# Pre-norm residual graph convolution with symmetric degree normalisation

A Trainium2 kernel in raw Bass, and a series of changes to it. Each change is traced through the code, then its result is given.

The kernel normalises and rectifies x, multiplies it by W on the tensor engine, and keeps the product in G as 32 row tiles. SP then streams the adjacency matrix, one 128-row tile at a time, through two buffers natural[0] and natural[1]. In the left pass ACT sums each tile's rows, Pool copies out the diagonal blocks and computes the degree scale, and DVE scales G and transposes blocks into two `at` slots that PE multiplies into four PSUM banks. Partial sums go to `acc`, and a right pass reloads the columns beyond the diagonal, adds the saved parts, and applies scale, bias, relu and residual before ACT stores the rows. Every order between engines comes from counted semaphores; T == 0 is mostly unrolled in Python and later T use register loops.

## The reference

~~~python
import numpy as np
import jax
import jax.numpy as jnp
def _softmax(x, axis=-1):
    return jax.nn.softmax(x, axis=axis)
def _gelu(x):
    return jax.nn.gelu(x, approximate=True)
def _silu(x):
    return jax.nn.silu(x)
def _sigmoid(x):
    return jax.nn.sigmoid(x)
def _layernorm(x, axis=-1, eps=1e-05):
    m = jnp.mean(x, axis=axis, keepdims=True)
    v = jnp.var(x, axis=axis, keepdims=True)
    return (x - m) / jnp.sqrt(v + eps)
def _scatter_add(tgt, idx, src, axis=0):
    return tgt.at[idx].add(src)
def _segment_sum(src, seg, n):
    return jax.ops.segment_sum(src, seg, n)
kernel_name = 'mk_adj_preln_d1_adj_r2_1dba7e'
def setup_inputs(seed: int=0):
    np.random.seed(seed)
    _w = jnp.asarray
    def _rec_inputs():
        import jax
        import jax.numpy as jnp
        _gk = jax.random.key(seed)
        x = -0.0002928 + 1 * jax.random.normal(jax.random.fold_in(_gk, 1), (4096, 256), jnp.float32)
        _a = jax.random.bernoulli(jax.random.fold_in(_gk, 2), 0.000488281, (4096, 4096))
        _a = jnp.logical_or(_a, jnp.swapaxes(_a, -1, -2))
        _a = jnp.logical_or(_a, jnp.eye(4096, dtype=bool))
        _af = _a.astype(jnp.float32)
        _af = _af * jax.random.uniform(jax.random.fold_in(_gk, 3), (4096, 4096), jnp.float32, 0.05, 1)
        adj = _af
        return (x, adj)
    x, adj = _rec_inputs()
    def _L0_gnn_setup():
        import jax, jax.numpy as jnp
        import numpy as np
        N = 4096
        DIN = 256
        DOUT = 256
        key = jax.random.key(seed)
        k1, k2, k3 = jax.random.split(key, 3)
        x = jax.random.normal(k1, (N, DIN), dtype=jnp.float32)
        adj = jax.random.uniform(k2, (N, N), dtype=jnp.float32)
        W = jax.random.normal(k3, (DIN, DOUT), dtype=jnp.float32) * (1.0 / np.sqrt(DIN))
        b = jnp.zeros((DOUT,), dtype=jnp.float32)
        return {'x': x, 'adj': adj, 'W': W, 'b': b}
    _L0_gnn_all = _L0_gnn_setup()
    _L0_gnn_in = {k: v for k, v in _L0_gnn_all.items() if k in ('W', 'b')}
    del _L0_gnn_all
    return {'x': x, 'adj': adj, 'L0_gnn_W': _L0_gnn_in['W'], 'L0_gnn_b': _L0_gnn_in['b']}
def reference(x, adj, L0_gnn_W, L0_gnn_b):
    import jax
    import jax.numpy as jnp
    def _L0_gnn_ref(x, adj, W, b):
        import jax, jax.numpy as jnp
        import numpy as np
        N = 4096
        DIN = 256
        DOUT = 256
        rowsum = adj.sum(axis=1)
        d_inv_sqrt = jnp.where(rowsum > 0, rowsum ** (-0.5), 0.0)
        normalized_adj = d_inv_sqrt[:, None] * adj * d_inv_sqrt[None, :]
        support = normalized_adj @ x
        out = support @ W + b
        return jax.nn.relu(out)
    h = jnp.maximum(_layernorm(x, axis=-1), 0.0)
    x = x + _L0_gnn_ref(h, adj, L0_gnn_W, L0_gnn_b)
    return x
_drawn_inputs = setup_inputs
def setup_inputs(seed=0):
    import zlib
    import numpy as np
    out = dict(_drawn_inputs(seed))
    spreads = {'L0_gnn_b': (0.0, 0.1)}
    factors = {}
    for name, (base, spread) in spreads.items():
        noise = np.random.default_rng([zlib.crc32(name.encode()), seed]).standard_normal(out[name].shape)
        drawn = base * np.exp(spread * noise) if base else spread * noise
        out[name] = jnp.asarray(drawn.astype(out[name].dtype))
    for name, factor in factors.items():
        out[name] = (out[name] * factor).astype(out[name].dtype)
    return out
~~~

## The kernel

This version passes the check below.

~~~python
from contextlib import ExitStack
import numpy as np
import concourse.bass as bass
from concourse import mybir
ALU = mybir.AluOpType
ACT = mybir.ActivationFunctionType
F32 = mybir.dt.float32
BF16 = mybir.dt.bfloat16
P = 128
QN = 4
R = 32
BANK = 512
DMA = 16
EPS = 1e-5
TINY = float(np.finfo(np.float32).tiny)
def at_least(eng, sem, value):
    if not isinstance(value, int) or value > 0:
        eng.wait_ge(sem, value)
def build(nc, x, adj, w, b, out):
    N, D = x.shape
    SPAN = N // QN
    NT = SPAN // R
    TG = 4
    NS = NT // TG
    GW = TG * R
    KD = D // P
    XP = 4
    XT = NT // XP
    adj_rows = adj.rearrange("(q t r) c -> t r q c", q=QN, r=R)
    x_rows = x.rearrange("(q t r) f -> q r t f", q=QN, r=R)
    out_rows = out.rearrange("(q t r) f -> t q r f", q=QN, r=R)
    def left_groups(T):
        return TG * (T * (T - 1) // 2 + T)
    def right_groups(T):
        return left_groups(NS) + TG * sum(NS - 1 - u for u in range(T))
    with ExitStack() as ctx:
        def sb(name, shape, dt=F32):
            return ctx.enter_context(nc.sbuf_tensor(name, shape, dt))
        def ps(name, shape):
            return ctx.enter_context(nc.psum_tensor(name, shape, F32))
        def sem(name):
            return ctx.enter_context(nc.semaphore(name))
        x_sb = sb("x_sb", [P, NT, D])
        w_sb = sb("w_sb", [P, KD, D])
        b_sb = sb("b_sb", [P, D])
        ident = sb("ident", [P, P])
        same_r = sb("same_r", [P, P])
        own_q = sb("own_q", [P, QN])
        minus_half = sb("minus_half", [P, XT])
        stats = sb("stats", [P, NT, 6])
        mean2 = sb("mean2", [P, XT])
        mean_dif = sb("mean_dif", [P, XT])
        mean_dif2 = sb("mean_dif2", [P, XT])
        m2 = sb("m2", [P, XT])
        m2_eps = sb("m2_eps", [P, XT])
        mean = sb("mean", [P, NT])
        var = sb("var", [P, NT])
        rstd = sb("rstd", [P, NT])
        xn = [sb(f"xn{e}", [P, D]) for e in range(2)]
        hT = [sb(f"hT{e}", [P, D]) for e in range(2)]
        natural = [sb(f"natural{e}", [P, QN, SPAN]) for e in range(2)]
        diag = [sb(f"diag{u}", [P, TG, QN, GW]) for u in range(2)]
        at = [sb(f"at{k}", [P, TG, P]) for k in range(2)]
        junk = sb("junk", [P, QN, SPAN], BF16)
        part_sum = sb("part_sum", [P, NT, QN])
        own_part = sb("own_part", [P, QN])
        row_sum = sb("row_sum", [P, 1])
        row_safe = [sb(f"row_safe{e}", [P, 1]) for e in range(2)]
        row_pos = [sb(f"row_pos{e}", [P, 1]) for e in range(2)]
        row_pow = sb("row_pow", [P, 1])
        d = sb("d", [P, NT])
        G = sb("G", [P, NT, D])
        acc = sb("acc", [P, NT - TG, D])
        total = sb("total", [P, D])
        biased = sb("biased", [P, D])
        result = [sb(f"result{e}", [P, D]) for e in range(2)]
        bank = ps("bank", [P, TG, BANK])
        ps_hT = [ps(f"ps_hT{e}", [P, BANK]) for e in range(2)]
        ps_sum = [ps(f"ps_sum{e}", [P, BANK]) for e in range(2)]
        x_landed = [sem(f"x_landed{c}") for c in range(XP)]
        w_landed = sem("w_landed")
        b_landed = sem("b_landed")
        consts_made = sem("consts_made")
        stats_step = sem("stats_step")
        var_ready = sem("var_ready")
        rstd_ready = sem("rstd_ready")
        xn_ready = sem("xn_ready")
        hT_made = sem("hT_made")
        hT_ready = sem("hT_ready")
        hw_made = sem("hw_made")
        hw_ready = sem("hw_ready")
        natural_landed = [sem(f"natural_landed{e}") for e in range(2)]
        natural_summed = sem("natural_summed")
        diag_copied = sem("diag_copied")
        sum_made = sem("sum_made")
        own_summed = sem("own_summed")
        sum_ready = sem("sum_ready")
        pow_done = sem("pow_done")
        d_ready = sem("d_ready")
        G_ready = sem("G_ready")
        at_ready = sem("at_ready")
        at_used = sem("at_used")
        acc_saved = sem("acc_saved")
        bank_taken = sem("bank_taken")
        biased_ready = sem("biased_ready")
        result_ready = sem("result_ready")
        stored = [sem(f"stored{e}") for e in range(2)]
        pool_step = sem("pool_step")
        block = ctx.enter_context(nc.Block())
        def pairs(eng, T):
            if T == 0:
                yield from range(2)
            else:
                with eng.Fori(0, 2) as h:
                    yield h
        def row(T, h, e):
            return TG * T + 2 * h + e
        @block.sync
        def _(sp):
            for c in range(XP):
                for q in range(QN):
                    sp.dma_start(x_sb[q * R:(q + 1) * R, c * XT:(c + 1) * XT, :],
                                 x_rows[q, :, c * XT:(c + 1) * XT, :]).then_inc(x_landed[c], DMA)
                if c == 0:
                    sp.dma_start(w_sb[:, :, :], w.rearrange("(k p) n -> p k n", p=P)).then_inc(w_landed, DMA)
                    sp.dma_start(b_sb[:, :], b.partition_broadcast(P)).then_inc(b_landed, DMA)
            def load(e, t, first):
                for q in range(QN):
                    sp.dma_start(natural[e][q * R:(q + 1) * R, :, first:SPAN],
                                 adj_rows[t, :, :, q * SPAN + first:(q + 1) * SPAN]).then_inc(
                                     natural_landed[e], DMA)
            for T in range(NS):
                for h in pairs(sp, T):
                    for e in range(2):
                        n = row(T, h, e)
                        if T >= 1:
                            before = left_groups(T - 1) + (3 + e) * (T - 1)
                            within = left_groups(T) + (1 + e) * T
                            sp.wait_ge(at_ready, h * (within - before) + before)
                        at_least(sp, natural_summed, n - 1)
                        at_least(sp, diag_copied, n - 1)
                        load(e, n, 0)
            for T in range(NS - 1):
                for h in pairs(sp, 1):
                    for e in range(2):
                        if T == 0:
                            before = left_groups(NS - 1) + (3 + e) * (NS - 1)
                            sp.wait_ge(natural_summed, NT)
                            sp.wait_ge(diag_copied, NT)
                        else:
                            before = right_groups(T - 1) + (3 + e) * (NS - T)
                        within = right_groups(T) + (1 + e) * (NS - 1 - T)
                        sp.wait_ge(at_ready, h * (within - before) + before)
                        load(e, row(T, h, e), GW * (T + 1))
        @block.scalar
        def _(act):
            for T in range(NS):
                for h in pairs(act, T):
                    for e in range(2):
                        n = row(T, h, e)
                        act.wait_ge(natural_landed[e], QN * DMA * (2 * T + h + 1))
                        at_least(act, natural_summed, n)
                        for q in range(QN):
                            last = nc.scalar.activation(junk[:, q, :], natural[e][:, q, :], ACT.Copy,
                                                        accum_out=part_sum[:, n, q:q + 1])
                        last.then_inc(natural_summed, 1)
                        if T >= 1:
                            act.wait_ge(at_used, left_groups(T) - TG + 2 * h + e + 1)
                            nc.scalar.copy(acc[:, n - TG, :], bank[:, 2 * h + e, 0:D]).then_inc(acc_saved, 1)
            def store(e, k, t):
                act.wait_ge(result_ready, k + 1)
                for q in range(QN):
                    act.dma_start(out_rows[t, q], result[e][q * R:(q + 1) * R, :]).then_inc(stored[e], DMA)
            for s in range(TG):
                store(s % 2, s, NT - TG + s)
            with act.Fori(0, (NT - TG) // 2) as i:
                for e in range(2):
                    store(e, TG + 2 * i + e, 2 * i + e)
            for e in range(2):
                act.wait_ge(stored[e], QN * DMA * (NT // 2))
        @block.gpsimd
        def _(pool):
            step = [0]
            def then(ins):
                step[0] += 1
                ins.then_inc(pool_step, 1)
                pool.wait_ge(pool_step, step[0])
            then(nc.gpsimd.memset(minus_half[:, :], -0.5))
            then(nc.gpsimd.memset(ident[:, :], 0.0))
            then(nc.gpsimd.memset(same_r[:, :], 0.0))
            then(nc.gpsimd.memset(own_q[:, :], 0.0))
            then(nc.gpsimd.affine_select(out=ident[:, :], in_=ident[:, :], compare_op=ALU.not_equal, fill=1.0,
                                         base=0, pattern=[[-1, P]], channel_multiplier=1))
            for q in range(QN):
                v = same_r[:, :].rearrange("p (a r) -> p a r", a=QN)
                then(nc.gpsimd.affine_select(out=v, in_=v, compare_op=ALU.not_equal, fill=1.0,
                                             base=-q * R, pattern=[[0, QN], [-1, R]], channel_multiplier=1))
                then(nc.gpsimd.memset(own_q[q * R:(q + 1) * R, q:q + 1], 1.0))
            pool.sem_inc(consts_made, 1)
            for c in range(XP):
                pool.wait_ge(var_ready, c + 1)
                nc.gpsimd.tensor_tensor(out=rstd[:, c * XT:(c + 1) * XT], in0=var[:, c * XT:(c + 1) * XT],
                                        in1=minus_half[:, :], op=ALU.pow).then_inc(rstd_ready, 1)
            for T in range(NS):
                for h in pairs(pool, T):
                    for e in range(2):
                        n = row(T, h, e)
                        pool.wait_ge(natural_landed[e], QN * DMA * (2 * T + h + 1))
                        if T >= 2:
                            pool.wait_ge(at_ready, left_groups(T - 1))
                        nc.gpsimd.tensor_copy(diag[T % 2][:, 2 * h + e],
                                              natural[e][:, :, T * GW:(T + 1) * GW]).then_inc(diag_copied, 1)
                        pool.wait_ge(sum_ready, n + 1)
                        nc.gpsimd.tensor_tensor(out=row_pow[:, :], in0=row_safe[e][:, :],
                                                in1=minus_half[:, 0:1], op=ALU.pow).then_inc(pow_done, 1)
                        pool.wait_ge(pow_done, n + 1)
                        nc.gpsimd.tensor_tensor(out=d[:, bass.ds(n, 1)], in0=row_pow[:, :],
                                                in1=row_pos[e][:, :], op=ALU.mult).then_inc(d_ready, 1)
        @block.vector
        def _(dve):
            stats_k = 0
            for c in range(XP):
                tiles = slice(c * XT, (c + 1) * XT)
                dve.wait_ge(x_landed[c], QN * DMA)
                with dve.Fori(c * XT, (c + 1) * XT) as t:
                    nc.vector.bn_stats(stats[:, t, :], x_sb[:, t, :]).then_inc(stats_step, 1)
                stats_k += XT
                dve.wait_ge(stats_step, stats_k)
                st = stats[:, tiles, :]
                nc.vector.tensor_tensor(out=mean2[:, :], in0=st[:, :, 1], in1=st[:, :, 4], op=ALU.add)
                nc.vector.tensor_tensor(out=mean_dif[:, :], in0=st[:, :, 1], in1=st[:, :, 4], op=ALU.subtract)
                nc.vector.tensor_tensor(out=m2[:, :], in0=st[:, :, 2], in1=st[:, :, 5],
                                        op=ALU.add).then_inc(stats_step, 1)
                stats_k += 1
                dve.wait_ge(stats_step, stats_k)
                nc.vector.tensor_scalar(mean[:, tiles], mean2[:, :], 0.5, None, ALU.mult)
                nc.vector.tensor_tensor(out=mean_dif2[:, :], in0=mean_dif[:, :], in1=mean_dif[:, :], op=ALU.mult)
                nc.vector.tensor_scalar(m2_eps[:, :], m2[:, :], 1.0 / D, EPS, ALU.mult,
                                        ALU.add).then_inc(stats_step, 1)
                stats_k += 1
                dve.wait_ge(stats_step, stats_k)
                nc.vector.scalar_tensor_tensor(out=var[:, tiles], in0=mean_dif2[:, :], scalar=0.25,
                                               in1=m2_eps[:, :], op0=ALU.mult, op1=ALU.add).then_inc(var_ready, 1)
            def normalise(i):
                for e in range(2):
                    t = 2 * i + e
                    at_least(dve, hT_made, t - 1)
                    nc.vector.tensor_scalar(xn[e][:, :], x_sb[:, t, :], mean[:, bass.ds(t, 1)],
                                            rstd[:, bass.ds(t, 1)], ALU.subtract, ALU.mult).then_inc(xn_ready, 1)
            def rectify(i):
                for e in range(2):
                    t = 2 * i + e
                    dve.wait_ge(hT_made, t + 1)
                    at_least(dve, hw_made, t - 1)
                    nc.vector.tensor_scalar(hT[e][:, :], ps_hT[e][:, 0:D], 0.0, None,
                                            ALU.max).then_inc(hT_ready, 1)
            def take_hw(i):
                for e in range(2):
                    t = 2 * i + e
                    dve.wait_ge(hw_made, t + 1)
                    nc.vector.tensor_copy(G[:, t, :], bank[:, e, 0:D]).then_inc(hw_ready, 1)
            dve.wait_ge(rstd_ready, XP)
            normalise(0)
            rectify(0)
            normalise(1)
            take_hw(0)
            with dve.Fori(1, NT // 2 - 1) as i:
                rectify(i)
                normalise(i + 1)
                take_hw(i)
            rectify(NT // 2 - 1)
            take_hw(NT // 2 - 1)
            def move(k, slot, src):
                at_least(dve, at_used, k - 1)
                nc.vector.transpose(at[slot][:, :, :].rearrange("p t (q r) -> p q t r", q=QN),
                                    src.rearrange("p q (t c) -> p q t c", c=R)).then_inc(at_ready, 1)
            def finish(e, k, t, used, summed):
                nc.vector.scalar_tensor_tensor(out=biased[:, :], in0=summed, scalar=d[:, bass.ds(t, 1)],
                                               in1=b_sb[:, :], op0=ALU.mult, op1=ALU.add).then_inc(biased_ready, 1)
                dve.wait_ge(biased_ready, k + 1)
                at_least(dve, stored[e], QN * DMA * used)
                nc.vector.scalar_tensor_tensor(out=result[e][:, :], in0=biased[:, :], scalar=0.0,
                                               in1=x_sb[:, t, :], op0=ALU.max, op1=ALU.add).then_inc(result_ready, 1)
            dve.wait_ge(consts_made, 1)
            dve.wait_ge(hw_ready, NT)
            for T in range(NS):
                for h in pairs(dve, T):
                    for e in range(2):
                        n = row(T, h, e)
                        dve.wait_ge(natural_landed[e], QN * DMA * (2 * T + h + 1))
                        def row_sums():
                            dve.wait_ge(sum_made, n + 1)
                            nc.vector.tensor_tensor_reduce(
                                out=own_part[:, :], in0=ps_sum[e][:, 0:QN], in1=own_q[:, :], scale=1.0,
                                scalar=0.0, op0=ALU.mult, op1=ALU.add,
                                accum_out=row_sum[:, :]).then_inc(own_summed, 1)
                            dve.wait_ge(own_summed, n + 1)
                            at_least(dve, d_ready, n - 1)
                            nc.vector.tensor_scalar(row_safe[e][:, :], row_sum[:, :], TINY, None, ALU.max)
                            nc.vector.tensor_scalar(row_pos[e][:, :], row_sum[:, :], 0.0, None,
                                                    ALU.is_gt).then_inc(sum_ready, 1)
                        if T == 0:
                            row_sums()
                        for g in range(T):
                            k = left_groups(T) + (2 * h + e) * T + g
                            move(k, (e * T + g) % 2, natural[e][:, :, g * GW:(g + 1) * GW])
                            if g == min(1, T - 1):
                                row_sums()
                        dve.wait_ge(d_ready, n + 1)
                        nc.vector.tensor_scalar(G[:, n, :], G[:, n, :], d[:, bass.ds(n, 1)], None,
                                                ALU.mult).then_inc(G_ready, 1)
                for s in range(TG):
                    if s == 0:
                        dve.wait_ge(diag_copied, TG * (T + 1))
                    move(left_groups(T) + TG * T + s, s % 2, diag[T % 2][:, s])
            for s in range(TG):
                dve.wait_ge(at_used, left_groups(NS) - TG + s + 1)
                nc.vector.tensor_copy(total[:, :], bank[:, s, 0:D]).then_inc(bank_taken, 1)
                dve.wait_ge(bank_taken, s + 1)
                finish(s % 2, s, NT - TG + s, s // 2, total[:, :])
            def finish_right(n, s, e, used, group_end):
                dve.wait_ge(at_used, group_end)
                nc.vector.tensor_tensor(out=total[:, :], in0=bank[:, s, 0:D], in1=acc[:, n, :],
                                        op=ALU.add).then_inc(bank_taken, 1)
                dve.wait_ge(bank_taken, TG + n + 1)
                finish(e, TG + n, n, used, total[:, :])
            dve.wait_ge(acc_saved, NT - TG)
            for T in range(NS - 1):
                W = NS - 1 - T
                for h in pairs(dve, T):
                    for e in range(2):
                        n = row(T, h, e)
                        dve.wait_ge(natural_landed[e], QN * DMA * (NT // 2 + 2 * T + h + 1))
                        for g in range(W):
                            k = right_groups(T) + (2 * h + e) * W + g
                            move(k, (e * W + g) % 2, natural[e][:, :, (T + 1 + g) * GW:(T + 2 + g) * GW])
                            if g == min(1, W - 1):
                                k_row = right_groups(T) + (2 * h + e) * W
                                if e == 1:
                                    finish_right(n - 1, 2 * h, 0, 2 + 2 * T + h, k_row)
                                elif T == 0 and h == 1:
                                    finish_right(n - 1, 1, 1, 2, k_row)
                                elif T > 0:
                                    finish_right(n - 1, h * -2 + 3, 1, 1 + 2 * T + h, k_row)
            n = NT - TG - 1
            finish_right(n, TG - 1, 1, 1 + NT // 2 - 2, right_groups(NS - 1))
        @block.tensor
        def _(pe):
            def transpose_rows(i):
                for e in range(2):
                    t = 2 * i + e
                    pe.wait_ge(xn_ready, t + 1)
                    at_least(pe, hT_ready, t - 1)
                    for f in range(KD):
                        last = nc.tensor.transpose(ps_hT[e][:, f * P:(f + 1) * P], xn[e][:, f * P:(f + 1) * P],
                                                   ident[:, :])
                    last.then_inc(hT_made, 1)
            def project(i):
                for e in range(2):
                    t = 2 * i + e
                    pe.wait_ge(hT_ready, t + 1)
                    at_least(pe, hw_ready, t - 1)
                    for f in range(KD):
                        last = nc.tensor.matmul(bank[:, e, 0:D], hT[e][:, f * P:(f + 1) * P], w_sb[:, f, :],
                                                start=(f == 0), stop=(f == KD - 1))
                    last.then_inc(hw_made, 1)
            pe.wait_ge(consts_made, 1)
            pe.wait_ge(w_landed, DMA)
            transpose_rows(0)
            transpose_rows(1)
            project(0)
            with pe.Fori(1, NT // 2 - 1) as i:
                transpose_rows(i + 1)
                project(i)
            project(NT // 2 - 1)
            def multiply(k, slot, s, g, first, last):
                pe.wait_ge(at_ready, k + 1)
                for j in range(TG):
                    mm = nc.tensor.matmul(bank[:, s, 0:D], at[slot][:, j, :], G[:, g * TG + j, :],
                                          start=(first and j == 0), stop=(last and j == TG - 1))
                mm.then_inc(at_used, 1)
            pe.wait_ge(hw_ready, NT)
            for T in range(NS):
                for h in pairs(pe, T):
                    for e in range(2):
                        n = row(T, h, e)
                        pe.wait_ge(natural_summed, n + 1)
                        at_least(pe, own_summed, n - 1)
                        nc.tensor.matmul(ps_sum[e][:, 0:QN], same_r[:, :], part_sum[:, n, :],
                                         start=True, stop=True).then_inc(sum_made, 1)
                        if T >= 1:
                            pe.wait_ge(acc_saved, n - TG + 1)
                        for g in range(T):
                            k = left_groups(T) + (2 * h + e) * T + g
                            multiply(k, (e * T + g) % 2, 2 * h + e, g, g == 0, False)
                pe.wait_ge(G_ready, TG * (T + 1))
                for s in range(TG):
                    multiply(left_groups(T) + TG * T + s, s % 2, s, T, T == 0, True)
            for T in range(NS - 1):
                W = NS - 1 - T
                for h in pairs(pe, T):
                    for e in range(2):
                        n = row(T, h, e)
                        pe.wait_ge(bank_taken, n + 1)
                        for g in range(W):
                            k = right_groups(T) + (2 * h + e) * W + g
                            multiply(k, (e * W + g) % 2, 2 * h + e, T + 1 + g, g == 0, g == W - 1)
INPUTS = ["x", "adj", "L0_gnn_W", "L0_gnn_b"]
def kernel(**inputs):
    import concourse.bacc as bacc
    from concourse.bass_utils import run_bass_kernel_spmd
    nc = bacc.Bacc("TRN2", target_bir_lowering=False, num_devices=1)
    arrays, args = {}, []
    for name in INPUTS:
        a = np.ascontiguousarray(inputs[name])
        arrays[f"in_{name}"] = a
        args.append(nc.dram_tensor(f"in_{name}", a.shape, mybir.dt.from_np(a.dtype), kind="ExternalInput").ap())
    out = nc.dram_tensor("out", arrays["in_x"].shape, F32, kind="ExternalOutput").ap()
    build(nc, *args, out)
    r = run_bass_kernel_spmd(nc, [arrays], core_ids=[0])
    return r.results[0]["out"]
~~~

## The check

Each version is built for the chip and then run in the instruction-level simulator with its race detector on. The run must end, and the outputs must be finite and agree with the reference within bounds. A version can fail by a data race (a PSUM bank conflict among them), a semaphore race, a deadlock, NaN or inf, wrong values, a read of memory that it has not written, or a refusal by the build. The simulator fills memory that was never written with NaN and refuses most reads of bytes that still belong to an earlier tile.

## Change 1, to the kernel above

~~~diff
--- before.py
+++ after.py
@@ -130,13 +130,13 @@
                                  adj_rows[t, :, :, q * SPAN + first:(q + 1) * SPAN]).then_inc(
                                      natural_landed[e], DMA)
             for T in range(NS):
-                for h in pairs(sp, T):
+                for h in pairs(sp, T // 2):
                     for e in range(2):
                         n = row(T, h, e)
                         if T >= 1:
                             before = left_groups(T - 1) + (3 + e) * (T - 1)
                             within = left_groups(T) + (1 + e) * T
-                            sp.wait_ge(at_ready, h * (within - before) + before)
+                            at_least(sp, at_ready, h * (within - before) + before)
                         at_least(sp, natural_summed, n - 1)
                         at_least(sp, diag_copied, n - 1)
                         load(e, n, 0)
~~~

The change unrolls SP's left-half load loop for T == 1 as well as T == 0, and issues its at_ready wait through at_least. Two things are to be checked: whether natural_summed and diag_copied alone cover every read of natural[e] wherever at_least emits no at_ready wait, and whether each remaining at_ready wait, constant or register-valued, still covers the last move out of natural[e].

For T == 0 and T == 1 `pairs` now yields Python integers for `h`. The threshold is 0 only at T == 1, h == 0, because `before` is `left_groups(0) + (3 + e) * 0`. Rows 4 and 5 there replace rows 2 and 3. Those are rows of T == 0, where DVE's `for g in range(T)` is empty, so ACT and Pool are the only readers. `n - 1` asks both counters for 3 and 4, which include rows 2 and 3. The ACT increment sits on the fourth activation of a strict FIFO queue, and ACT waited for the landing first, so the old load is also over. At T == 0, rows 2 and 3 ask for 1 and 2, covering rows 0 and 1.

At T == 1, h == 1 the constants are 5 and 6: four diagonal moves plus the single move of rows 4 and 5, k = 4 and 5. From T == 2 `h` is a register, so `at_least` emits the wait. At T == 2 the values are 7 + e, just past k = 6 + e of rows 6 and 7, and 14 + 2e, just past the two moves of rows 8 and 9.

Verdict: it passes the check.

Result: the version passed the check.

## Change 2, to the kernel above

This one passes the check and is taken as given; a later change starts from it.

~~~diff
--- before.py
+++ after.py
@@ -341,7 +341,7 @@
                                 elif T == 0 and h == 1:
                                     finish_right(n - 1, 1, 1, 2, k_row)
                                 elif T > 0:
-                                    finish_right(n - 1, h * -2 + 3, 1, 1 + 2 * T + h, k_row)
+                                    finish_right(n - 1, 3 - 2 * h, 1, 1 + 2 * T + h, k_row)
             n = NT - TG - 1
             finish_right(n, TG - 1, 1, 1 + NT // 2 - 2, right_groups(NS - 1))
         @block.tensor
~~~

## Change 3, to the kernel above

~~~diff
--- before.py
+++ after.py
@@ -61,7 +61,7 @@
         natural = [sb(f"natural{e}", [P, QN, SPAN]) for e in range(2)]
         diag = [sb(f"diag{u}", [P, TG, QN, GW]) for u in range(2)]
         at = [sb(f"at{k}", [P, TG, P]) for k in range(2)]
-        junk = sb("junk", [P, QN, SPAN], BF16)
+        junk = sb("junk", [P, SPAN], BF16)
         part_sum = sb("part_sum", [P, NT, QN])
         own_part = sb("own_part", [P, QN])
         row_sum = sb("row_sum", [P, 1])
@@ -159,14 +159,14 @@
                     for e in range(2):
                         n = row(T, h, e)
                         act.wait_ge(natural_landed[e], QN * DMA * (2 * T + h + 1))
-                        at_least(act, natural_summed, n)
                         for q in range(QN):
-                            last = nc.scalar.activation(junk[:, q, :], natural[e][:, q, :], ACT.Copy,
+                            last = nc.scalar.activation(junk[:, :], natural[e][:, q, :], ACT.Copy,
                                                         accum_out=part_sum[:, n, q:q + 1])
                         last.then_inc(natural_summed, 1)
-                        if T >= 1:
-                            act.wait_ge(at_used, left_groups(T) - TG + 2 * h + e + 1)
-                            nc.scalar.copy(acc[:, n - TG, :], bank[:, 2 * h + e, 0:D]).then_inc(acc_saved, 1)
+                if T >= 1:
+                    for n in range(TG * (T - 1), TG * T):
+                        act.wait_ge(at_used, left_groups(T) - TG + n % TG + 1)
+                        nc.scalar.copy(acc[:, n, :], bank[:, n % TG, 0:D]).then_inc(acc_saved, 1)
             def store(e, k, t):
                 act.wait_ge(result_ready, k + 1)
                 for q in range(QN):
~~~

The change shrinks junk to one SPAN-wide row, drops ACT's wait on natural_summed, and moves the acc copies after all four row sums of each T. Two things are to be checked: whether all four rows of each T can reach natural_landed before ACT increments acc_saved for that T, and whether successive activations may overwrite junk with no wait between them.

At T == 2 ACT must sum rows 8 to 11 before its first copy raises `acc_saved` from 4 to 5. PE waits for that 5 before row 8's first `multiply`, so `at_used` stays at 12. DVE's moves k = 12 and 13 pass `at_least(dve, at_used, k - 1)`, but row 9's k = 14 needs 13, which leaves `at_ready` at 14. SP loads row 11 only when `at_ready` reaches 16, and ACT waits for that row with `natural_landed[1]` at 384. ACT, SP, DVE and PE wait in a circle: a deadlock.

A second fault stands earlier in the run. `junk` is now 1,024 bf16 values per partition, and all four activations of a row write `junk[:, :]`. On row 0 ACT waits once, for `natural_landed[0]` at 64, then issues q = 0 and q = 1. No wait separates them, and only the last activation increments a semaphore. The q = 1 write is unsynchronised with the q = 0 write to the same bytes, at T == 0, long before the circle can close. No line reads `junk`, so this overlap alone would not harm a chip, but the race detector rejects it.

Verdict: it fails with a data race.

Result: the version failed with a data race.

~~~text
RaceCondition: Single-core race (core 0)
WRITE(junk) without proper synchronization with prior op WRITE(junk) which is Activation instruction #1, but this WRITE is only synchronized with Activation instructions through #0.
Prior Instruction I-1039 : ACT Activation wait:S[natural_landed0]>=64 out=[dt.bfloat16@junk_set:[[1024, 128], [1, 1024]], dt.float32@part_sum_set:[[128, 128], [1, 1]]] in=[dt.float32@natural0_set:[[4096, 128], [1, 1024]], 0, 1, 0] func=ActivationFunctionType.Copy 
Current Instruction I-1040 : ACT Activation out=[dt.bfloat16@junk_set:[[1024, 128], [1, 1024]], dt.float32@part_sum_set+1:[[128, 128], [1, 1]]] in=[dt.float32@natural0_set+1024:[[4096, 128], [1, 1024]], 0, 1, 0] func=ActivationFunctionType.Copy 
~~~

## Change 4, to the kernel above

This one passes the check and is taken as given; a later change starts from it.

~~~diff
--- before.py
+++ after.py
@@ -136,7 +136,7 @@
                         if T >= 1:
                             before = left_groups(T - 1) + (3 + e) * (T - 1)
                             within = left_groups(T) + (1 + e) * T
-                            sp.wait_ge(at_ready, h * (within - before) + before)
+                            at_least(sp, at_ready, h * (within - before) + before)
                         at_least(sp, natural_summed, n - 1)
                         at_least(sp, diag_copied, n - 1)
                         load(e, n, 0)
~~~

## Change 5, on top of change 4

~~~diff
--- before.py
+++ after.py
@@ -136,9 +136,7 @@
                         if T >= 1:
                             before = left_groups(T - 1) + (3 + e) * (T - 1)
                             within = left_groups(T) + (1 + e) * T
-                            at_least(sp, at_ready, h * (within - before) + before)
-                        at_least(sp, natural_summed, n - 1)
-                        at_least(sp, diag_copied, n - 1)
+                            sp.wait_ge(at_ready, before + h * (within - before))
                         load(e, n, 0)
             for T in range(NS - 1):
                 for h in pairs(sp, 1):
~~~

The change removes SP's natural_summed and diag_copied waits before the left-half loads and waits on at_ready directly, with before written first. Two things are to be checked: whether rows loaded at T == 0 and at the start of T == 1 are still held until natural[e] has been read, and whether at_ready at later T implies that ACT and Pool have finished with natural[e].

The only wait left in SP's left-half loop stands under `if T >= 1:`, so at T == 0 SP issues the loads of rows 0 to 3 with nothing between them. Rows 0 and 2 both go to `natural[0]`; q = 0 of each writes partitions 0 to 31 over all four blocks of 1,024 columns. Each of these DMAs adds 16 to `natural_landed[0]`, which SP never waits on. The Trainium skill's page "DMA: Bandwidth & Descriptors" states that data descriptors carry no barrier, so a later one may finish its write before an earlier one. Row 2 can therefore write `natural[0]` while row 0 is still landing, or before ACT and Pool have read it: a data race. At T == 1, h == 0 the threshold is 0 and holds rows 4 and 5 against nothing.

At T == 2 both moves of row 8 come before `row_sums`, so `at_ready` at 14 does not show that ACT has summed row 8. From T == 3 `row_sums` stands after g = 1, and its `sum_made` wait brings ACT in. No wait before row n's last move covers Pool's copy of row n. These reloads are unheld too, but row 2's load is issued first.

Verdict: it fails with a data race.

Result: the version failed with a data race.

~~~text
RaceCondition: Single-core race (core 0)
WRITE(natural0) without proper synchronization with prior op WRITE(natural0) that updates natural_landed0 to 16, but this WRITE only waited on natural_landed0 >= 0. Both are SDMA packets (numbered per (queue, engine) ring, over the whole run, in the order their producers registered them): prior is packets on HWDGE queue of SP (qSPDynamicHW) engines 0,1,2,3,4,5,6,7,8,9,10,11,12,13,14,15 (#18 on engine 0); current is packets on HWDGE queue of SP (qSPDynamicHW) engines 0,1,2,3,4,5,6,7,8,9,10,11,12,13,14,15 (#26 on engine 0): same ring (engine 0), but no packet from #18 up to (not including) #26 c [cut]
[cut]
~~~

## Change 6, on top of change 1

~~~diff
--- before.py
+++ after.py
@@ -136,7 +136,7 @@
                         if T >= 1:
                             before = left_groups(T - 1) + (3 + e) * (T - 1)
                             within = left_groups(T) + (1 + e) * T
-                            at_least(sp, at_ready, h * (within - before) + before)
+                            sp.wait_ge(at_ready, h * (within - before) + before)
                         at_least(sp, natural_summed, n - 1)
                         at_least(sp, diag_copied, n - 1)
                         load(e, n, 0)
~~~

The change makes SP's at_ready wait before the left-half loads a direct wait_ge again, while T == 1 stays unrolled with Python integers for h. Two things are to be checked: whether wait_ge accepts the constant 0 that arises at T == 1 with h == 0, and whether the natural_summed and diag_copied waits there cover every read of natural[e] before its reload.

At T == 1 `pairs(sp, T // 2)` yields Python 0 and 1. For h == 0 `before` is `left_groups(0) + (3 + e) * 0`, so `sp.wait_ge(at_ready, 0)` is issued for rows 4 and 5. `wait_ge` takes plain integers, and 0 is an ordinary one: a Python loop that waits for `i * 32` issues it on its first trip. A count is never below 0, so SP passes at once and the wait orders nothing.

What orders those reloads is the pair of waits after it. Rows 4 and 5 replace rows 2 and 3, which were loaded at T == 0. DVE's `for g in range(T)` makes no moves there, so the readers are ACT's four activations and Pool's one `tensor_copy` per row. With `n - 1` at 3 and 4, `natural_summed` and `diag_copied` must include row 2 and row 3. ACT's increment is on its fourth activation, in a strict FIFO queue, and Pool's is on the copy itself. At h == 1 DVE also reads rows 4 and 5, one move each, k = 4 and 5; the constants 5 and 6 cover them. Every read precedes its reload.

Verdict: it passes the check.

Result: the version passed the check.

## Change 7, on top of change 2

~~~diff
--- before.py
+++ after.py
@@ -61,7 +61,7 @@
         natural = [sb(f"natural{e}", [P, QN, SPAN]) for e in range(2)]
         diag = [sb(f"diag{u}", [P, TG, QN, GW]) for u in range(2)]
         at = [sb(f"at{k}", [P, TG, P]) for k in range(2)]
-        junk = sb("junk", [P, QN, SPAN], BF16)
+        junk = sb("junk", [P, SPAN], BF16)
         part_sum = sb("part_sum", [P, NT, QN])
         own_part = sb("own_part", [P, QN])
         row_sum = sb("row_sum", [P, 1])
@@ -133,6 +133,8 @@
                 for h in pairs(sp, T):
                     for e in range(2):
                         n = row(T, h, e)
+                        at_least(sp, natural_summed, n - 1)
+                        at_least(sp, diag_copied, n - 1)
                         if T >= 1:
                             before = left_groups(T - 1) + (3 + e) * (T - 1)
                             within = left_groups(T) + (1 + e) * T
@@ -150,7 +152,7 @@
                         else:
                             before = right_groups(T - 1) + (3 + e) * (NS - T)
                         within = right_groups(T) + (1 + e) * (NS - 1 - T)
-                        sp.wait_ge(at_ready, h * (within - before) + before)
+                        sp.wait_ge(at_ready, before + h * (within - before))
                         load(e, row(T, h, e), GW * (T + 1))
         @block.scalar
         def _(act):
@@ -159,14 +161,14 @@
                     for e in range(2):
                         n = row(T, h, e)
                         act.wait_ge(natural_landed[e], QN * DMA * (2 * T + h + 1))
-                        at_least(act, natural_summed, n)
                         for q in range(QN):
-                            last = nc.scalar.activation(junk[:, q, :], natural[e][:, q, :], ACT.Copy,
+                            last = nc.scalar.activation(junk[:, :], natural[e][:, q, :], ACT.Copy,
                                                         accum_out=part_sum[:, n, q:q + 1])
                         last.then_inc(natural_summed, 1)
-                        if T >= 1:
-                            act.wait_ge(at_used, left_groups(T) - TG + 2 * h + e + 1)
-                            nc.scalar.copy(acc[:, n - TG, :], bank[:, 2 * h + e, 0:D]).then_inc(acc_saved, 1)
+                if T >= 1:
+                    for n in range(TG * (T - 1), TG * T):
+                        act.wait_ge(at_used, left_groups(T) - TG + n % TG + 1)
+                        nc.scalar.copy(acc[:, n, :], bank[:, n % TG, 0:D]).then_inc(acc_saved, 1)
             def store(e, k, t):
                 act.wait_ge(result_ready, k + 1)
                 for q in range(QN):
~~~

The change shares one junk row without ACT's natural_summed wait, moves the acc copies after each T's row sums, repeats SP's natural_summed and diag_copied waits ahead of its left-half at_ready wait, and swaps a sum's operands in its right-half wait. Two things are to be checked: whether successive activations may overwrite junk unsynchronised, and whether all four rows of each T can reach natural_landed before ACT increments acc_saved for that T.

`junk` now has shape `[P, SPAN]`, and the q loop writes `junk[:, :]` four times per row. On row 0 ACT waits for `natural_landed[0]` at 64 and then issues q = 0 and q = 1. Both write the same 1,024 values on every partition; the only increment is on q = 3, and no wait stands inside the loop. The second write is therefore unsynchronised with the first, and the race detector stops at this pair. Nothing reads `junk`, so a chip would not be harmed by this alone.

The acc copies hold a second fault, reached only at T == 2. ACT sums rows 8 to 11 before raising `acc_saved` past 4. PE waits for 5 before multiplying row 8, so `at_used` stays at 12. DVE needs 13 for k = 14, the first move of row 9, so `at_ready` stays at 14. SP needs 16 to load row 11, which ACT awaits: a closed circle. SP's left-half waits all still precede the load, and the swapped sum keeps its value, so neither adds a fault.

Verdict: it fails with a data race.

Result: the version failed with a data race.

~~~text
RaceCondition: Single-core race (core 0)
WRITE(junk) without proper synchronization with prior op WRITE(junk) which is Activation instruction #1, but this WRITE is only synchronized with Activation instructions through #0.
Prior Instruction I-1071 : ACT Activation wait:S[natural_landed0]>=64 out=[dt.bfloat16@junk_set:[[1024, 128], [1, 1024]], dt.float32@part_sum_set:[[128, 128], [1, 1]]] in=[dt.float32@natural0_set:[[4096, 128], [1, 1024]], 0, 1, 0] func=ActivationFunctionType.Copy 
Current Instruction I-1072 : ACT Activation out=[dt.bfloat16@junk_set:[[1024, 128], [1, 1024]], dt.float32@part_sum_set+1:[[128, 128], [1, 1]]] in=[dt.float32@natural0_set+1024:[[4096, 128], [1, 1024]], 0, 1, 0] func=ActivationFunctionType.Copy 
~~~
